# Two-layer bidirectional WKV network with shared and routed expert feed-forward

A Trainium2 kernel in raw Bass, and a series of changes to it. Each change is traced through the code, then its result is given.

The build appends instructions to five `Line` lists, one per engine, and every `put` or `Ring.start` returns a semaphore token that later entries may wait on; the lists are replayed by `Line.run` once the build is complete. For each layer, `fronts` advances the generators `wkv`, `front`, `route` and `tables` by `tasks.turn()`, while the shared expert is applied to sixteen 128-token tiles by `gu`, `hturn` and `down`. Weights arrive piece by piece in the two `ST` buffers, and `wsplit` divides each piece into float16 halves in `Whi` and `Wlo`. The routed blocks, 39 in layer 0 and 128 in layer 1, then gather token rows, run the same three steps and add their results to `Y` by indirect DMA. Rotating buffers are protected by stored tokens such as `xs["free"]`, `wt["free"]` and `st["done"]`, and shared PSUM banks by `Bank`.

## The inputs

The reference program's inputs, by name, type and shape:

~~~text
x: float32 [4, 512, 512]
fside_BxSxS_0: float32 [4, 512, 512]
cond_512: float32 [4, 128]
L0_cond_w: float32 [512]
L0_cond_u: float32 [512]
L0_ffn_rms_weight: float32 [512]
L0_ffn_router_w: float32 [512, 8]
L0_ffn_w_gate: float32 [8, 512, 256]
L0_ffn_w_up: float32 [8, 512, 256]
L0_ffn_w_down: float32 [8, 256, 512]
L0_ffn_sw_gate: float32 [512, 256]
L0_ffn_sw_up: float32 [512, 256]
L0_ffn_sw_down: float32 [256, 512]
L1_cond_w: float32 [512]
L1_cond_u: float32 [512]
L1_ffn_gate_w: float32 [32, 512]
L1_ffn_w1: float32 [32, 512, 352]
L1_ffn_w2: float32 [32, 352, 512]
L1_ffn_w3: float32 [32, 512, 352]
L1_ffn_sw1: float32 [512, 704]
L1_ffn_sw2: float32 [704, 512]
L1_ffn_sw3: float32 [512, 704]
~~~

## The kernel

This version passes the check below. Parts that the changes do not touch are left out, as marked.

~~~python
from contextlib import ExitStack
import concourse.bass as bass
from concourse import mybir
P = 128
T = 2048
D = 512
NT = T // P
ROWS = T + 512
CAP = 512
F32 = mybir.dt.float32
F16 = mybir.dt.float16
I32 = mybir.dt.int32
U32 = mybir.dt.uint32
ALU = mybir.AluOpType
ACT = mybir.ActivationFunctionType
AX_X = mybir.AxisListType.X
XS = 8.0
WS = 64.0
UN = 1.0 / (XS * WS)
LAYERS = (
    dict(E=8, K=2, F=256, NK=2, NB=39, W=3072),
    dict(E=32, K=6, F=352, NK=3, NB=128, W=4352),
)
WCH = (((0, 1024), (1024, 1024), (2048, 1024)), ((0, 1088), (1088, 1088), (2176, 1088), (3264, 1088)))
class Line:
    def __init__(self, sem):
        self.sem, self.n, self.todo, self.seen = sem, 0, [], {}
    def wait(self, after):
        for tok in after:
            if tok is None:
                continue
            sem, v = tok
            if self.seen.get(id(sem), 0) < v:
                self.seen[id(sem)] = v
                self.todo.append((0, sem, v))
    def put(self, fn, *after):
        self.wait(after)
        self.n += 1
        self.todo.append((1, fn, (self.sem, 1)))
        return self.sem, self.n
    def then(self, fn, *after):
        return self.put(fn, (self.sem, self.n) if self.n else None, *after)
    def run(self, eng):
        for kind, a, b in self.todo:
            if kind == 0:
                eng.wait_ge(a, b)
            elif kind == 2:
                a()
            else:
                a().then_inc(*b)
class Ring:
    def __init__(self, sems):
        self.sems, self.v = sems, [0] * len(sems)
    def start(self, line, slot, fn, *after):
        line.wait(after)
        self.v[slot] += 16
        line.todo.append((1, fn, (self.sems[slot], 16)))
        return self.sems[slot], self.v[slot]
class Bank:
    def __init__(self, t):
        self.t, self.tok, self.busy = t, None, False
    def take(self):
        while self.busy:
            yield
        self.busy = True
    def give(self, tok):
        self.tok, self.busy = tok, False
class Tasks:
    def __init__(self):
        self.live = []
    def start(self, gen):
        self.live.append(gen)
    def turn(self):
        for g in list(self.live):
            if next(g, self) is self:
                self.live.remove(g)
E30 = 10686474581524.463
def build(nc, xtok, fT, cst, svec, cond, rms, rout, gatew, W0, W1, Y1):
    with ExitStack() as ctx:
        ctx.enter_context(nc.allow_low_precision(reason="sums of at most 16 ones are exact in float16"))
        def sb(name, shape, dt=F32):
            return ctx.enter_context(nc.sbuf_tensor(name, shape, dt))
        def sem(name):
            return ctx.enter_context(nc.semaphore(name))
        def ring(name, n):
            return Ring([sem(f"{name}{i}") for i in range(n)])
        X = [nc.dram_tensor(f"xrows{l}", [ROWS, D + LAYERS[l]["E"]], F32, kind="Internal").ap() for l in range(2)]
        Y0 = nc.dram_tensor("y0rows", [ROWS, D], F32, kind="Internal").ap()
        Y = [Y0, Y1]
        psG = [[ctx.enter_context(nc.psum_tensor(f"psG{a}{c}", [P, 512], F32)) for c in range(2)] for a in range(2)]
        psX = ctx.enter_context(nc.psum_tensor("psX", [P, 512], F32))
        psH = ctx.enter_context(nc.psum_tensor("psH", [P, 512], F32))
        psO = [ctx.enter_context(nc.psum_tensor(f"psO{a}", [P, 512], F32)) for a in range(2)]
        C = sb("C", [P, 528])
# ... lines 95 to 107 left out
        ST = [sb(f"ST{i}", [P, 1088]) for i in range(2)]
        WK = [{n: sb(f"wk{n}{i}", [P, 512]) for n in ("K", "EK", "EU", "EKV", "NF", "DF")} for i in range(2)]
        RT = [sb(f"RT{i}", [P, 4, 512]) for i in range(2)]
        XT = [sb(f"XT{i}", [P, 512]) for i in range(4)]
        BS = sb("BS", [P, 512])
        XR = [sb(f"XR{i}", [P, 512]) for i in range(2)]
        HT32 = sb("HT32", [P, 512])
        cnd = HT32[:, :].rearrange("p (b k) -> p b k", b=4)
        sm = sb("sm", [P, NT, 4])
        XSp = [sb(f"XSp{i}", [P, 2, 512], F16) for i in range(4)]
        XG = [sb(f"XG{i}", [P, D + 32]) for i in range(3)]
        zero = XG[0]
        WSL = sb("WSL", [P, 8])
        jnk = sb("jnk", [P, 8])
        H32 = [sb(f"H32{i}", [P, 384]) for i in range(2)]
        HS = [sb(f"HS{i}", [P, 2, 384], F16) for i in range(2)]
        OB = [sb(f"OB{i}", [P, 512]) for i in range(4)]
        lg = sb("lg", [P, 4, 32])
        mx = sb("mx", [P, 4, 8])
        ix = sb("ix", [P, 4, 8], U32)
        ixf = sb("ixf", [P, 4, 8])
        ex = sb("ex", [P, 4, 32])
        et = sb("et", [P, 4, 8])
        s1 = sb("s1", [P, 4, 1])
        s2 = sb("s2", [P, 4, 1])
        OH = sb("OH", [P, 4 * 6 * 32])
        OT = sb("OT", [P, 4 * 6 * 32])
        mask = sb("mask", [P, 4, 32], F16)
        mred = sb("mred", [P, 32], F16)
        macc = [sb(f"macc{i}", [P, 32], F16) for i in range(5)]
        Wd = [sb(f"Wd{i}", [P, 4, 32]) for i in range(2)]
        posb = sb("posb", [P, 16 * 8])
        gq = sb("gq", [P, 96])
        gi = sb("gi", [P, 96], I32)
        gj = sb("gj", [P, 96])
        qa = sb("qa", [P, 96])
        ja = sb("ja", [P, 96])
        cn = sb("cn", [P, 4, 8])
        cni = sb("cni", [P, 8], I32)
        ebf = sb("ebf", [P, 39])
        ebi = gi[:, 48:87]
        ohB = sb("ohB", [P, 39, 8], F16)
        AB = [RT[1][:, i, :].bitcast(F16).rearrange("p (a r n) -> p a r n", a=2, r=4) for i in range(2)]
        AB1 = [Whi[:, 21760 + 1024 * i:22784 + 1024 * i].rearrange("p (a r n) -> p a r n", a=2, r=4) for i in range(2)]
        idf = U32f
        idt = OT[:, 0:128]
        idx = [sb("idx0", [P, 39], U32), posb[:, :].bitcast(U32)]
        pe, act, dve, pool, sp = (Line(sem(n)) for n in ("s_pe", "s_act", "s_dve", "s_pool", "s_sp"))
        s_c, s_z = ring("s_c", 1), ring("s_z", 1)
        r_k, r_x, r_st, r_g, r_o = ring("r_k", 2), ring("r_x", 4), ring("r_st", 2), ring("r_g", 3), ring("r_o", 4)
        r_y = ring("r_y", 4)
        r_xr = [ring("r_xr0", 2), ring("r_xr1", 2)]
        r_wd = [ring("r_wd0", 2), ring("r_wd1", 2)]
        V, A, G = nc.vector, nc.scalar, nc.gpsimd
        S = nc.sync
        for dst, src in ((C[:, :], cst), (sv[:, :], svec), (cnd[:, :, :], cond), (rmsb[:, :], rms),
                         (rw[0][:, :, :], rout), (rw[1][:, :, :], gatew)):
            t_c = s_c.start(sp, 0, lambda d=dst, s=src: S.dma_start(d, s))
        t_z = dve.put(lambda: V.memset(zero[:, :], 0.0))
        dve.put(lambda: V.memset(ones16[:, :], 1.0))
        dve.put(lambda: V.memset(ones[:, :], 1.0))
        t_half = dve.put(lambda: V.memset(half[:, :], -0.5))
        for h in H32:
            dve.put(lambda h=h: V.memset(h[:, :], 0.0))
        dve.put(lambda: V.tensor_copy(iota16[:, :], iota), t_c)
        t_c16 = dve.put(lambda: V.tensor_copy(U16[:, :], U32f))
        t = dve.then(lambda: V.tensor_reduce(cs[:, 0, 0:4], cnd[:, :, :], AX_X, ALU.add), t_c)
        t = act.put(lambda: A.activation(cs[:, 1, 0:4], cs[:, 0, 0:4], ACT.Exp, scale=-1.0), t)
# ... lines 176 to 187 left out
        def dummies():
            for k in range(4):
                rows = slice(T + P * k, T + P * k + P)
                for dst, w in ((X[0], D + 8), (X[1], D + 32), (Y[0], D), (Y[1], D)):
                    t = s_z.start(sp, 0, lambda d=dst, r=rows, w=w: S.dma_start(d[r, :], zero[:, 0:w]), t_z)
            t_dummy.append(t)
        wk = dict(n=0, half=0, done=0)
        wf = {}
        rt_ready, rt_free = {}, {(0, 0): [], (0, 1): []}
        def wkv(l, b, c, bank):
            n = wk["n"]
            wk["n"] += 1
            s = n % 2
            B = WK[s]
            k = B["K"]
            t_k = r_k.start(sp, s, lambda: S.dma_start(k[:, :], fT[c * P:c * P + P, b * 512:b * 512 + 512]),
                            wf.get(("k", n - 2)))
            u = sv[:, 8 + 4 * l + c:9 + 4 * l + c]
            dc = dec[:, l, c, b:b + 1].to_broadcast([P, 512])
            yield
            a0 = dve.put(lambda: V.tensor_scalar(B["EK"][:, :], k[:, :], 30.0, None, ALU.min), t_k, wf.get(("e", n - 2)))
            e1 = act.put(lambda: A.activation(B["EU"][:, :], k[:, :], ACT.Exp, bias=u), t_k, t_c, wf.get(("e", n - 2)))
            e0 = act.put(lambda: A.activation(B["EK"][:, :], B["EK"][:, :], ACT.Exp), a0)
            yield
            p0 = pool.put(lambda: G.tensor_tensor(B["EKV"][:, :], B["EK"][:, :], k[:, :], ALU.mult), e0, wf.get(("e", n - 2)))
            p1 = dve.put(lambda: V.scalar_tensor_tensor(out=B["EU"][:, :], in0=B["EU"][:, :], scalar=E30,
                                                        in1=B["EK"][:, :], op0=ALU.min, op1=ALU.subtract), e0, e1)
            p2 = pool.put(lambda: G.tensor_tensor(k[:, :], B["EU"][:, :], k[:, :], ALU.mult), p1, p0)
            yield
            while n >= 2 and ("d", n - 2) not in wf:
                yield
            dve.put(lambda: V.tensor_tensor_scan(B["DF"][:, :], dc, B["EK"][:, :], 0.0, ALU.mult, ALU.add), e0, t_dec, wf.get(("d", n - 2)))
            d1 = dve.then(lambda: V.tensor_tensor_scan(B["EK"][:, ::-1], dc, B["EK"][:, ::-1], 0.0, ALU.mult, ALU.add), p0)
            t1 = pool.put(lambda: G.tensor_tensor(B["DF"][:, :], B["DF"][:, :], B["EK"][:, :], ALU.add), d1)
            t2 = pool.put(lambda: G.tensor_tensor(B["DF"][:, :], B["DF"][:, :], B["EU"][:, :], ALU.add), t1)
            yield
            while n >= 2 and ("m", n - 2) not in wf:
                yield
            dve.put(lambda: V.tensor_tensor_scan(B["NF"][:, :], dc, B["EKV"][:, :], 0.0, ALU.mult, ALU.add), p0, wf.get(("m", n - 2)))
            d3 = dve.then(lambda: V.tensor_tensor_scan(B["EKV"][:, ::-1], dc, B["EKV"][:, ::-1], 0.0, ALU.mult, ALU.add))
            q0 = pool.put(lambda: G.tensor_tensor(B["NF"][:, :], B["NF"][:, :], B["EKV"][:, :], ALU.add), d3)
            q1 = pool.put(lambda: G.tensor_tensor(B["NF"][:, :], B["NF"][:, :], k[:, :], ALU.add), q0, p2)
            wf["k", n] = wf["e", n] = q1
            wk["half"] += 1
# ... lines 232 to 243 left out
            def tr():
                for q in range(4):
                    m = nc.tensor.transpose(bank.t[:, q * P:q * P + P], B["NF"][:, q * P:q * P + P], ident)
                return m
# ... lines 248 to 259 left out
        tile_xs, tile_x, lgt, xrow = {}, {}, {}, {}
        def load_x(l, i, *after):
            s = xt["n"] % len(XT)
            xt["n"] += 1
            src = (xtok if l == 0 else Y0)[i * P:i * P + P, :]
            tile_x[l, i] = (s, r_x.start(sp, s, lambda: S.dma_start(XT[s][:, :], src), xt["free"][s], *after))
        def front(l, i, bx, bl):
# ... lines 267 to 269 left out
            R = XR[o]
            rt = RT[b % 2][:, q, :]
            E = LAYERS[l]["E"]
# ... lines 273 to 298 left out
            def tr():
                for q in range(4):
                    m = nc.tensor.transpose(bx.t[:, q * P:q * P + P], R[:, q * P:q * P + P], ident)
                return m
# ... lines 303 to 316 left out
            def lgm():
                for q in range(4):
                    m = nc.tensor.matmul(bl.t[:, 0:E], HT32[:, q * P:q * P + P], rw[l][:, q, :],
                                         start=(q == 0), stop=(q == 3))
                return m
# ... lines 322 to 332 left out
        def bc(ap, shape):
            return ap.to_broadcast(shape)
        def route(l, b, bl):
            L = LAYERS[l]
            E, K = L["E"], L["K"]
# ... lines 338 to 376 left out
            if b == 0:
                n = dve.then(lambda: V.tensor_copy(macc[1][:, 0:E], mred[:, 0:E]), n, rb["mac"])
            else:
                n = dve.then(lambda: V.tensor_tensor(macc[b + 1][:, 0:E], macc[b][:, 0:E], mred[:, 0:E], ALU.add), n)
            def excl():
                for q in range(4):
                    outp = psl[:, q * E:q * E + E]
                    m = nc.tensor.matmul(outp, U16[:, :], mask[:, q, 0:E], start=True, stop=(q == 0 and b == 0))
                    for r in range(q):
                        m = nc.tensor.matmul(outp, ones16[:, :], mask[:, r, 0:E], start=False,
                                             stop=(r == q - 1 and b == 0))
                    if b:
                        m = nc.tensor.matmul(outp, ones16[:, :], macc[b][:, 0:E], start=False, stop=True)
                return m
            yield from bl.take()
            m = pe.put(excl, mk, n, t_c16, bl.tok)
            rb["mask"] = m
            rb["mac"] = m
            if l == 0:
                pb = posb[:, b * 32:b * 32 + 32]
                yield
                t = dve.then(lambda: V.tensor_copy(pb, psl[:, 0:32]), m)
                bl.give(t)
                rb["n", l] = b + 1
                return
            yield
            t = dve.then(lambda: V.tensor_tensor(
                ot, o, bc(psl[:, 0:4 * E].rearrange("p (q e) -> p q e", q=4).unsqueeze(2), [P, 4, K, E]), ALU.mult), m, a)
            bl.give(t)
            ks = slice(b * 4 * K, (b + 1) * 4 * K)
            t = dve.then(lambda: V.tensor_reduce(gq[:, ks].rearrange("p (q k) -> p q k", q=4), ot, AX_X, ALU.add), t)
# ... lines 408 to 413 left out
            t = dve.then(lambda: V.tensor_scalar(gj[:, ks], gq[:, ks], float(CAP), -1000.0, ALU.is_ge, ALU.mult), t)
            rb["slots"] = dve.then(lambda: V.tensor_tensor(qa[:, ks], qa[:, ks], gj[:, ks], ALU.add), t)
            yield
            yield from tables(1, bl, b)
        def split_slot(ks, t):
            t = dve.then(lambda: V.tensor_copy(gi[:, ks], gq[:, ks]), t)
            t = dve.then(lambda: V.tensor_single_scalar(gi[:, ks], gi[:, ks], 7, ALU.arith_shift_right), t)
            t = dve.then(lambda: V.tensor_copy(gj[:, ks], gi[:, ks]), t)
            return dve.then(lambda: V.scalar_tensor_tensor(out=qa[:, ks], in0=gj[:, ks], scalar=-128.0, in1=gq[:, ks],
                                                          op0=ALU.mult, op1=ALU.add), t)
        def starts0(bl):
            yield from bl.take()
            psl = bl.t
            m = pe.put(lambda: nc.tensor.matmul(psl[:, 0:8], ones16[:, :], macc[4][:, 0:8], start=True, stop=True),
                       bl.tok, rb["mac"], (dve.sem, dve.n))
            rb["mac"] = m
            t = dve.then(lambda: V.tensor_scalar(cni[:, :], psl[:, 0:8], 127.0, None, ALU.add), m)
            bl.give(t)
            yield
            t = dve.then(lambda: V.tensor_single_scalar(cni[:, :], cni[:, :], 7, ALU.arith_shift_right), t)
            t = dve.then(lambda: V.tensor_copy(cn[:, 0, :], cni[:, :]), t)
            t = dve.then(lambda: V.tensor_tensor_scan(cn[:, 1, :], ones[:, :], cn[:, 0, :], 0.0, ALU.mult, ALU.add), t)
            t = dve.then(lambda: V.tensor_tensor(cn[:, 2, :], cn[:, 1, :], cn[:, 0, :], ALU.subtract), t)
            t = dve.then(lambda: V.tensor_scalar(cn[:, 2, :], cn[:, 2, :], 128.0, None, ALU.mult), t)
            pv = posb[:, :].rearrange("p (i e) -> p i e", i=16)
            ov = OH[:, 0:256].rearrange("p (i k e) -> p i k e", i=16, k=2)
            t = dve.then(lambda: V.tensor_tensor(pv, pv, bc(cn[:, 2:3, :], [P, 16, 8]), ALU.add), t)
            t = dve.then(lambda: V.tensor_tensor(ov, ov, bc(pv.unsqueeze(2), [P, 16, 2, 8]), ALU.mult), t)
            ks = slice(0, 32)
            t = dve.then(lambda: V.tensor_reduce(gq[:, ks].rearrange("p (i k) -> p i k", i=16), ov, AX_X, ALU.add), t)
            t = split_slot(ks, t)
            rb["slots"] = dve.then(lambda: V.tensor_copy(ja[:, ks], gj[:, ks]), t)
            yield
            u = dve.then(lambda: V.tensor_tensor(ohB[:, :, :], bc(cn[:, 1:2, :], [P, 39, 8]),
                                                bc(iota[:, 0:39].unsqueeze(2), [P, 39, 8]), ALU.is_le))
            u = dve.then(lambda: V.tensor_reduce(ebf[:, :].unsqueeze(2), ohB[:, :, :], AX_X, ALU.add), u)
            u = dve.then(lambda: V.tensor_scalar(ebf[:, :], ebf[:, :], 7.0, None, ALU.min), u)
            dve.then(lambda: V.tensor_copy(ebi, ebf[:, :]), u)
            u = dve.then(lambda: V.tensor_tensor(ohB[:, :, :], bc(iota[:, 0:8].unsqueeze(1), [P, 39, 8]),
                                                bc(ebf[:, :].unsqueeze(2), [P, 39, 8]), ALU.is_equal), u)
            rb["experts"] = u
            yield from tables(0, bl)
        def tables(l, bl, b=None):
            L = LAYERS[l]
            K, NB = L["K"], L["NB"]
            A16, B16 = [v[:, 0] for v in rb["onehots"]], [v[:, 1] for v in rb["onehots"]]
            t = rb["slots"]
            free = [None, None]
            yield from bl.take()
            psl = bl.t
            g0, ng = (0, 8) if l == 0 else (b * K, K)
            for g in range(ng):
                s = g % 2
                for r in range(4):
                    n = 4 * (g0 + g) + r
                    i = n // K
                    dve.put(lambda s=s, r=r, n=n: V.tensor_scalar(A16[s][:, r, :], iota16[:, :], qa[:, n:n + 1], None,
                                                                  ALU.is_equal), t, free[s], *rb["ab"])
                    d = dve.put(lambda s=s, r=r, n=n, i=i: V.tensor_scalar(
                        B16[s][:, r, 0:NB], iota16[:, 0:NB], ja[:, n:n + 1], tid[:, i:i + 1], ALU.is_equal, ALU.mult))
                yield
                def mm(g=g, s=s):
                    for r in range(4):
                        m = nc.tensor.matmul(psl[:, 0:NB], A16[s][:, r, :], B16[s][:, r, 0:NB],
                                             start=(g == 0 and r == 0), stop=(g == ng - 1 and r == 3))
                    return m
                free[s] = pe.put(mm, d, bl.tok)
            rb["ab"] = [free[0], free[1]]
            m = rb["tab"] = free[s]
            yield
            if l == 1:
                if b == 0:
                    t = dve.then(lambda: V.tensor_copy(idf[:, :], psl[:, 0:NB]), m)
                else:
                    t = dve.then(lambda: V.tensor_tensor(idf[:, :], psl[:, 0:NB], idf[:, :], ALU.add), m)
                bl.give(t)
                rb["n", l] = b + 1
                if b < 3:
                    return
                src = idf[:, :]
            else:
                src = psl[:, 0:NB]
            u = dve.then(lambda: V.scalar_tensor_tensor(out=idt[:, 0:NB], in0=src, scalar=0.0,
                                                        in1=dconst[:, 0:NB], op0=ALU.is_equal, op1=ALU.mult), m)
            t = dve.then(lambda: V.scalar_tensor_tensor(out=idx[l][:, 0:NB], in0=src, scalar=-1.0,
                                                        in1=idt[:, 0:NB], op0=ALU.add, op1=ALU.add), u)
            if l == 0:
                bl.give(t)
            rb["table", l] = t
        wt = dict(n=0, free=[None] * 2, ahead=None)
        wq = []
        def wadd(src, dst, pieces, after, low, said):
            wq.extend((src, dst, p, after, low, said) for p in pieces)
        def wstep():
            now, wt["ahead"] = wt["ahead"], None
            if wq:
                src, dst, (c0, cw), after, low, said = wq.pop(0)
                s = wt["n"] % 2
                wt["n"] += 1
                t = r_st.start(sp, s, lambda: S.dma_start(ST[s][:, 0:cw], src[:, c0:c0 + cw]), wt["free"][s])
                wt["ahead"] = (s, t, dst + c0, cw, after, low, said)
            if now:
                wsplit(*now)
        def wsplit(s, t, at, cw, after, low, said):
            st_, hi, lo = ST[s][:, 0:cw], Whi[:, at:at + cw], Wlo[:, at:at + cw]
            if low == "pool":
                a = act.put(lambda: A.activation(st_, st_, ACT.Copy, scale=WS), t)
                a = act.put(lambda: A.copy(hi, st_), a, after)
                a = pool.put(lambda: G.tensor_tensor(lo, st_, hi, ALU.subtract), a, after)
            else:
                a = act.put(lambda: A.activation(hi, st_, ACT.Copy, scale=WS), t, after)
                a = dve.put(lambda: V.scalar_tensor_tensor(out=lo, in0=st_, scalar=WS, in1=hi,
                                                           op0=ALU.mult, op1=ALU.subtract), a, after)
            wt["free"][s] = a
            said(a)
        def wflush():
            while wq or wt["ahead"]:
                wstep()
        blocks = []
        st = dict(g=0, h=[None, None], hs=[None, None], o=[None, None], ob=[None] * 4, sg=None,
                  gf=[None, None], chain=[], last=None, xg=[None] * 3, px=None, ph=None, lo=0, ended=0)
        def gather(n):
            if n >= len(blocks) or blocks[n]["kind"] != "routed" or "g" in blocks[n]:
                return
            B = blocks[n]
# ... lines 539 to 547 left out
        def turn(n):
            if n >= len(blocks) or blocks[n]["kind"] != "routed":
                return
            B = blocks[n]
            l, s, j = B["l"], B["xg"], B["j"]
            w = WSL[:, n % 8:n % 8 + 1]
            def tr():
                for q in range(4):
                    m = nc.tensor.transpose(psX[:, q * P:q * P + P], XG[s][:, q * P:q * P + P], ident)
                return m
            m = pe.put(tr, B["g"], st["px"])
            if l == 0:
                u = dve.put(lambda: V.tensor_tensor_reduce(jnk[:, :], XG[s][:, D:D + 8], ohB[:, j, :], 1.0, 0.0,
                                                           ALU.mult, ALU.add, w), B["g"], st.get("u"))
            else:
                e = j // 4
                u = dve.put(lambda: V.tensor_copy(w, XG[s][:, D + e:D + e + 1]), B["g"])
            st["u"] = u
            B["u"] = u
            st["xg"][s] = (m, u)
            z = xs["n"] % len(XSp)
            xs["n"] += 1
            h = act.put(lambda: A.activation(XSp[z][:, 0, :], psX[:, :], ACT.Copy, scale=XS), m, xs["free"][z])
            lo = dve.put(lambda: V.scalar_tensor_tensor(out=XSp[z][:, 1, :], in0=psX[:, :], scalar=XS,
                                                        in1=XSp[z][:, 0, :], op0=ALU.mult, op1=ALU.subtract), h)
            st["px"] = lo
            B["xs"] = (z, lo)
        def gu(n):
            B = blocks[n]
            l = B["l"]
            F = LAYERS[l]["F"]
            z, t = B["xs"]
            a = n % 2
            hx = XSp[z]
            def mm():
                if B.get("reg"):
                    j = B["j"]
                    r = nc.tensor.value_load(ebi[0:1, j:j + 1], min_val=0, max_val=7)
                    B["rv"] = r
                    def w(half, off, n):
                        return half[:, bass.ds(r * 3072 + off, n)]
                else:
                    def w(half, off, n):
                        return half[:, B["w"] + off:B["w"] + off + n]
                B["wf"] = w
                if l == 0:
                    outs = [(psG[a][0][:, 0:512], 0, 512)]
                else:
                    outs = [(psG[a][0][:, 0:F], 0, F), (psG[a][1][:, 0:F], F, F)]
                for q in range(4):
                    off = q * 2 * F
                    for x, half in ((0, Whi), (0, Wlo), (1, Whi)):
                        first, last = q == 0 and x == 0 and half is Whi, q == 3 and x == 1
                        for o, c, nn in outs:
                            m = nc.tensor.matmul(o, hx[:, x, q * P:q * P + P], w(half, off + c, nn),
                                                 start=first, stop=last)
                return m
            m = pe.put(mm, t, st["gf"][a], *B["wt"])
            B["gu"] = m
            if B.get("endx", True):
                xs["free"][z] = m
            post.append(lambda: gu_ew(n, m))
        def gu_ew(n, m):
            B = blocks[n]
            l, a = B["l"], n % 2
            F = LAYERS[l]["F"]
            g, u = (psG[a][0][:, 0:F], psG[a][0][:, F:2 * F]) if l == 0 else (psG[a][0][:, 0:F], psG[a][1][:, 0:F])
            H = H32[a][:, 0:F]
            s = act.put(lambda: A.activation(H, g, ACT.Tanh, scale=0.5 * UN), m, st["h"][a])
            s = dve.put(lambda: V.scalar_tensor_tensor(out=H, in0=H, scalar=1.0, in1=g, op0=ALU.add, op1=ALU.mult), s)
            h = dve.put(lambda: V.scalar_tensor_tensor(out=H, in0=H, scalar=0.5 * XS * UN * UN, in1=u,
                                                       op0=ALU.mult, op1=ALU.mult), s)
            st["gf"][a] = h
            B["h"] = h
        def hturn(n):
            B = blocks[n]
            a = n % 2
            NK = LAYERS[B["l"]]["NK"]
            def tr():
                for q in range(NK):
                    m = nc.tensor.transpose(psH[:, q * P:q * P + P], H32[a][:, q * P:q * P + P], ident)
                return m
            m = pe.put(tr, B["h"], st["ph"])
            st["h"][a] = m
            post.append(lambda: hturn_ew(n, m))
        def hturn_ew(n, m):
            B = blocks[n]
            a = n % 2
            w = LAYERS[B["l"]]["NK"] * P
            h = act.put(lambda: A.copy(HS[a][:, 0, 0:w], psH[:, 0:w]), m, st["hs"][a])
            lo = dve.put(lambda: V.tensor_tensor(HS[a][:, 1, 0:w], psH[:, 0:w], HS[a][:, 0, 0:w], ALU.subtract), h)
            st["ph"] = lo
            B["hs"] = lo
        def down(n):
            B = blocks[n]
            l, a = B["l"], n % 2
            L = LAYERS[l]
            NK = L["NK"]
            o = B.get("bank", B["o"] % 2)
            off0 = 8 * L["F"]
            def mm():
                for q in range(NK):
                    for x, half in ((0, Whi), (0, Wlo), (1, Whi)):
                        m = nc.tensor.matmul(psO[o][:, :], HS[a][:, x, q * P:q * P + P],
                                             B["wf"](half, off0 + q * 512, 512),
                                             start=(q == 0 and x == 0 and half is Whi and B["first"]),
                                             stop=(q == NK - 1 and x == 1 and B["last"]))
                return m
            m = pe.put(mm, B["hs"], st["o"][o] if B["first"] else None)
            st["hs"][a] = m
            B["done"] = m
            st["done"] = m
            if B["last"]:
                post.append(lambda: down_ew(n, m))
        def down_ew(n, m):
            B = blocks[n]
            l = B["l"]
            o = B.get("bank", B["o"] % 2)
            k = B["o"] % 4
            if B["kind"] == "shared":
                s, _ = tile_x[l, B["i"]]
                i = B["i"]
# ... lines 670 to 672 left out
                w = r_y.start(sp, k, lambda: S.dma_start(Y[l][i * P:i * P + P, :], OB[k][:, :]), t)
                st["chain"].append(w)
                st["ended"] = i + 1
            else:
                j = B["j"]
                t = act.put(lambda: A.activation(OB[k][:, :], psO[o][:, :], ACT.Copy,
                                                 scale=WSL[:, n % 8:n % 8 + 1]), m, B["u"], st["ob"][k])
                if l == 0 or j % 4 == 0:
                    st["cur"] = st["chain"]
                    st["chain"] = []
                w = r_o.start(pool, k, lambda: G.indirect_dma_start(
                    out=Y[l][:, :], out_offset=bass.IndirectOffsetOnAxis(ap=idx[l][:, j:j + 1], axis=0),
                    in_=OB[k][:, :], in_offset=None, compute_op=ALU.add), t, *t_dummy, *st["cur"])
                st["chain"].append(w)
            st["o"][o] = t
            st["ob"][k] = w
        post = []
        def drain():
            while post:
                post.pop(0)()
        def step(n):
            gather(n + 3)
            turn(n + 1)
            gu(n)
            tasks.turn()
            drain()
            rest(n)
            drain()
        def rest(n):
            if n - 1 >= st["lo"]:
                hturn(n - 1)
            if n - 2 >= st["lo"]:
                down(n - 2)
        def flush():
            n = len(blocks)
            drain()
            hturn(n - 1)
            down(n - 2)
            drain()
            down(n - 1)
            drain()
            st["lo"] = n
        no = [0]
        def add(**kw):
            kw.setdefault("first", True)
            kw.setdefault("last", True)
            kw["o"] = no[0]
            if kw["last"]:
                no[0] += 1
            blocks.append(kw)
            return len(blocks) - 1
        tasks = Tasks()
        bX, bF, bL, bO = Bank(psX), Bank(psG[0][1]), Bank(psG[1][1]), Bank(psO[1])
        rb["ab"] = []
        rb["onehots"] = AB
        def fronts(l, wkvs, bw, bx, bl, done, xready, shared, weights, after_fronts):
            st["ended"] = 0
            xt["base"] = xt["n"]
            nf = ns = nr = nx = 0
            live = []
            routing = [None]
            rb["n", l] = 0
            fr["nbase", l] = 0
            tailed = False
            def counted(gen, what):
                yield from gen
                what[0] += 1
            fin = [0]
            t0 = fr["turned"]
            while ns < NT or not tailed or tasks.live:
                if wkvs and wk["n"] - wk["half"] < 2:
                    tasks.start(wkv(*wkvs.pop(0), bw))
                while nx < NT and nx < st["ended"] + 4 and nx <= nf + 2:
                    load_x(l, nx, *xready)
                    nx += 1
                if nf < nx and nf - (fr["turned"] - t0) < 2 and (l, nf // 4) in rt_ready:
                    tasks.start(counted(front(l, nf, bx, bl), fin))
                    nf += 1
                if nr < 4 and fin[0] >= 4 * nr + 4 and rb["n", l] == nr:
                    tasks.start(route(l, nr, bl))
                    nr += 1
                if not tailed and rb["n", l] == 4:
                    tasks.start(after_fronts())
                    tailed = True
                tasks.turn()
                drain()
                weights()
                if l == 0:
                    tasks.turn()
                if ns < NT and (l, ns) in tile_xs:
                    shared(ns)
                    ns += 1
        wsh, w0 = [], []
        wadd(W0[8], 7 * 3072, WCH[0], None, "pool", wsh.append)
        for e in range(7):
            wadd(W0[e], e * 3072, WCH[0], None, "pool", w0.append)
        cnt = [0]
        def weights0():
            if not t_dummy:
                dummies()
            cnt[0] += 1
            if cnt[0] % 2 == 0:
                wstep()
        def shared0(i):
            n = add(kind="shared", l=0, i=i, xs=tile_xs[0, i], w=7 * 3072, wt=[wsh[-1]])
            gu(n)
            rest(n)
            return 1
        def tail0():
            RTlast = [fr["base"]]
            rb["ab"] = RTlast
            yield from starts0(bL)
        fronts(0, [(0, b, c) for b in range(4) for c in range(4)], bX, bF, bL, None, [], shared0, weights0, tail0)
        flush()
        wadd(W0[7], 7 * 3072, WCH[0], st["done"], "pool", w0.append)
        wflush()
        rt_free[1, 1] = [fr["base"], rb["tab"]]
        base = len(blocks)
        rows = [xrow[0, 14], xrow[0, 15]] + wd_tok[0]
        for j in range(39):
            add(kind="routed", l=0, j=j, reg=True, ready=rb["table", 0], rows=rows, wt=[w0[-1], rb["experts"]])
        for n in (base, base + 1, base + 2):
            gather(n)
        st["px"] = bX.tok
        turn(base)
        todo = [(1, b, c) for b in range(2) for c in range(4)]
        for n in range(base, base + 39):
            if todo and wk["n"] - wk["half"] < 2:
                tasks.start(wkv(*todo.pop(0), bF))
            step(n)
        while tasks.live or todo:
            if todo and wk["n"] - wk["half"] < 2:
                tasks.start(wkv(*todo.pop(0), bF))
            tasks.turn()
        flush()
        end0 = st["done"]
        done0 = list(st["chain"])
        st["chain"] = []
        order = [32, 33] + list(range(32))
        slot = {e: (m % 5) * 4352 for m, e in enumerate(order)}
        wtok, last_use = {}, {}
        def load1(m, *pieces):
            e = order[m]
            after = end0 if m < 5 else last_use[order[m - 5]]
            wadd(W1[e], slot[e], [WCH[1][p] for p in pieces], after, "dve", lambda t: wtok.__setitem__(e, t))
        for m in range(5):
            load1(m, 0, 1, 2, 3)
        for _ in range(9):
            wstep()
        rb["onehots"] = AB1
        rb["ab"] = [end0]
        bX.tok = st["px"]
        bO.tok = st["o"][1]
        cnt = [0]
        def weights1():
            pass
        def shared1(i):
            for hf in range(2):
                n = add(kind="shared", l=1, i=i, xs=tile_xs[1, i], w=slot[32 + hf], wt=[wtok[32 + hf]], bank=0,
                        first=(hf == 0), last=(hf == 1), endx=(hf == 1))
                gu(n)
                tasks.turn()
                drain()
                rest(n)
                tasks.turn()
                drain()
            if i >= 1:
                wstep()
            return 0
        fronts(1, [(1, b, c) for b in (2, 3) for c in range(4)], bX, bX, bO, None, done0, shared1, weights1,
               lambda: iter(()))
        wflush()
        st["o"][1] = bO.tok
        st["px"] = bX.tok
        base = len(blocks)
        rows = [xrow[1, 14], xrow[1, 15]] + wd_tok[1]
        for j in range(128):
            add(kind="routed", l=1, j=j, ready=rb["table", 1], rows=rows, w=slot[j // 4])
        for n in (base, base + 1, base + 2):
            gather(n)
        turn(base)
        for g in range(128):
            n = base + g
            blocks[n]["wt"] = [wtok[g // 4]]
            step(n)
            if g == 2:
                last_use[32] = last_use[33] = blocks[base - 1]["done"]
            if g % 4 == 2 and g > 4:
                last_use[g // 4 - 1] = blocks[base + g - 3]["done"]
            if g == 3:
                load1(5, 0, 1, 2, 3)
                load1(6, 0, 1, 2, 3)
            if g % 4 == 3 and 7 <= 6 + g // 4 < 34:
                load1(6 + g // 4, 0, 1, 2, 3)
            if g >= 3:
                wstep()
            if g < 12:
                wstep()
        flush()
        last = [(r_o.sems[k], r_o.v[k]) for k in range(4)] + [(r_y.sems[k], r_y.v[k]) for k in range(4)]
        sp.wait(last)
        block = ctx.enter_context(nc.Block())
        @block.sync
        def _(eng):
            sp.run(eng)
        @block.gpsimd
        def _(eng):
            pool.run(eng)
        @block.scalar
        def _(eng):
            act.run(eng)
        @block.vector
        def _(eng):
            dve.run(eng)
        @block.tensor
        def _(eng):
            pe.run(eng)
def kernel(**inputs):
# ... lines 891 to 903 left out
    def cols(v):
        return v.reshape(4, 128).T
# ... lines 906 to 911 left out
    def pack(gate, up, downw, nk):
        e, _, F = gate.shape
        gu = np.concatenate([gate, up], axis=2).reshape(e, 4, 128, 2 * F).transpose(0, 2, 1, 3).reshape(e, 128, 8 * F)
        dp = np.zeros((e, nk * 128, 512), np.float32)
        dp[:, :F] = downw
        dp = dp.reshape(e, nk, 128, 512).transpose(0, 2, 1, 3).reshape(e, 128, nk * 512)
        return np.ascontiguousarray(np.concatenate([gu, dp], axis=2))
    W0 = pack(np.concatenate([f["L0_ffn_w_gate"], f["L0_ffn_sw_gate"][None]]),
              np.concatenate([f["L0_ffn_w_up"], f["L0_ffn_sw_up"][None]]),
              np.concatenate([f["L0_ffn_w_down"], f["L0_ffn_sw_down"][None]]), 2)
    def halves(a):
        return a.reshape(512, 2, 352).transpose(1, 0, 2)
# ... lines 924 to 928 left out
    for name, a in (("x", x), ("fT", fT), ("cst", cst), ("svec", svec), ("cond", cond), ("rms", rms),
                    ("rout", rout), ("gatew", gatew), ("W0", W0), ("W1", W1)):
        arrays[name] = a
        args.append(nc.dram_tensor(name, list(a.shape), mybir.dt.from_np(a.dtype), kind="ExternalInput").ap())
    out = nc.dram_tensor("out", [ROWS, D], F32, kind="ExternalOutput").ap()
# ... lines 934 to 937 left out
~~~

## The check

Each version is built for the chip and then run in the instruction-level simulator with its race detector on. The run must end, and the outputs must be finite and agree with the reference within bounds. A version can fail by a data race (a PSUM bank conflict among them), a semaphore race, a deadlock, NaN or inf, wrong values, a read of memory that it has not written, or a refusal by the build. The simulator fills memory that was never written with NaN and refuses most reads of bytes that still belong to an earlier tile.

## Change 1, to the kernel above

~~~diff
--- before.py
+++ after.py
@@ -725,7 +725,7 @@
         bX, bF, bL, bO = Bank(psX), Bank(psG[0][1]), Bank(psG[1][1]), Bank(psO[1])
         rb["ab"] = []
         rb["onehots"] = AB
-        def fronts(l, wkvs, bw, bx, bl, done, xready, shared, weights, after_fronts):
+        def fronts(l, wkvs, bw, bx, bl, done, xready, shared, weights, after_fronts, after_shared):
             st["ended"] = 0
             xt["base"] = xt["n"]
             nf = ns = nr = nx = 0
@@ -762,29 +762,33 @@
                 if ns < NT and (l, ns) in tile_xs:
                     shared(ns)
                     ns += 1
+                    if ns == NT:
+                        flush()
+                        after_shared()
         wsh, w0 = [], []
         wadd(W0[8], 7 * 3072, WCH[0], None, "pool", wsh.append)
         for e in range(7):
             wadd(W0[e], e * 3072, WCH[0], None, "pool", w0.append)
-        cnt = [0]
+        cnt = [0, 0]
         def weights0():
             if not t_dummy:
                 dummies()
             cnt[0] += 1
-            if cnt[0] % 2 == 0:
+            if cnt[0] % 2 == 0 or cnt[1]:
                 wstep()
         def shared0(i):
             n = add(kind="shared", l=0, i=i, xs=tile_xs[0, i], w=7 * 3072, wt=[wsh[-1]])
             gu(n)
             rest(n)
             return 1
+        def last0():
+            wadd(W0[7], 7 * 3072, WCH[0], st["done"], "pool", w0.append)
+            cnt[1] = 1
         def tail0():
             RTlast = [fr["base"]]
             rb["ab"] = RTlast
             yield from starts0(bL)
-        fronts(0, [(0, b, c) for b in range(4) for c in range(4)], bX, bF, bL, None, [], shared0, weights0, tail0)
-        flush()
-        wadd(W0[7], 7 * 3072, WCH[0], st["done"], "pool", w0.append)
+        fronts(0, [(0, b, c) for b in range(4) for c in range(4)], bX, bF, bL, None, [], shared0, weights0, tail0, last0)
         wflush()
         rt_free[1, 1] = [fr["base"], rb["tab"]]
         base = len(blocks)
@@ -811,13 +815,17 @@
         order = [32, 33] + list(range(32))
         slot = {e: (m % 5) * 4352 for m, e in enumerate(order)}
         wtok, last_use = {}, {}
+        parts = {}
+        def split_in(e, t):
+            wtok[e] = t
+            parts[e] = parts.get(e, 0) + 1
         def load1(m, *pieces):
             e = order[m]
             after = end0 if m < 5 else last_use[order[m - 5]]
-            wadd(W1[e], slot[e], [WCH[1][p] for p in pieces], after, "dve", lambda t: wtok.__setitem__(e, t))
+            wadd(W1[e], slot[e], [WCH[1][p] for p in pieces], after, "pool" if m < 5 else "dve", lambda t: split_in(e, t))
         for m in range(5):
             load1(m, 0, 1, 2, 3)
-        for _ in range(9):
+        for _ in range(2):
             wstep()
         rb["onehots"] = AB1
         rb["ab"] = [end0]
@@ -825,8 +833,12 @@
         bO.tok = st["o"][1]
         cnt = [0]
         def weights1():
-            pass
+            cnt[0] += 1
+            if cnt[0] <= 9 or cnt[0] % 3 == 0:
+                wstep()
         def shared1(i):
+            while parts.get(33, 0) < 4:
+                wstep()
             for hf in range(2):
                 n = add(kind="shared", l=1, i=i, xs=tile_xs[1, i], w=slot[32 + hf], wt=[wtok[32 + hf]], bank=0,
                         first=(hf == 0), last=(hf == 1), endx=(hf == 1))
@@ -840,8 +852,7 @@
                 wstep()
             return 0
         fronts(1, [(1, b, c) for b in (2, 3) for c in range(4)], bX, bX, bO, None, done0, shared1, weights1,
-               lambda: iter(()))
-        wflush()
+               lambda: iter(()), wflush)
         st["o"][1] = bO.tok
         st["px"] = bX.tok
         base = len(blocks)
~~~

The change moves layer 0's `flush` and the queuing of `W0[7]`, and layer 1's `wflush`, into `fronts` after the last shared tile, and spreads the first five layer 1 loads over `weights1` and `shared1`, split on Pool. Two things are to be checked: whether `W0[7]` enters `Whi` and `Wlo` only after the last shared matmul, and whether `wtok[33]` covers all four pieces when `shared1` reads it.

`shared0(15)` queues `gu(15)`, and its `rest` reaches `down(13)`. `flush()` then queues `down(14)` and `down(15)`, and `down` stores its token in `st["done"]`. `last0` runs after that and hands the token to `wadd`, so in `wsplit` the copy into `hi` and the Pool subtraction into `lo` both name it as `after`. The Trainium skill, "TensorE: Matmul & The Clock Gate", has matmuls complete in program order, so this one count covers the reads of all sixteen tiles in the slot at `7 * 3072`. `W0[7]` enters behind them.

`load1` queues four pieces per load, and `wstep` pops the oldest, so the pieces of 33 are splits five to eight. Each calls `split_in`, which replaces `wtok[33]` and counts `parts[33]`. All twenty pieces are queued before `fronts`, so the loop to four ends. `add` therefore stores the Pool token of the fourth piece. That subtraction waited for the copy into `hi`, and the earlier Pool splits stand ahead of it in the same count, so the token covers `Whi` and `Wlo`.

Verdict: it passes the check.

Result: the version passed the check.

## Change 2, to the kernel above

This one passes the check and is taken as given; a later change starts from it.

~~~diff
--- before.py
+++ after.py
@@ -757,8 +757,6 @@
                 tasks.turn()
                 drain()
                 weights()
-                if l == 0:
-                    tasks.turn()
                 if ns < NT and (l, ns) in tile_xs:
                     shared(ns)
                     ns += 1
~~~

## Change 3, on top of change 1

~~~diff
--- before.py
+++ after.py
@@ -822,7 +822,7 @@
         def load1(m, *pieces):
             e = order[m]
             after = end0 if m < 5 else last_use[order[m - 5]]
-            wadd(W1[e], slot[e], [WCH[1][p] for p in pieces], after, "pool" if m < 5 else "dve", lambda t: split_in(e, t))
+            wadd(W1[e], slot[e], [WCH[1][p] for p in pieces], after, "pool" if 2 <= m < 5 else "dve", lambda t: split_in(e, t))
         for m in range(5):
             load1(m, 0, 1, 2, 3)
         for _ in range(2):
~~~

The change has the first two layer 1 weight loads, those of `order` entries 32 and 33, split by the "dve" branch of `wsplit`, leaving the next three on "pool". Two things are to be checked: whether `wt["free"]` keeps each `ST` buffer until its last reader on either engine ends, and whether the DVE tokens in `wtok` cover every `Whi` and `Wlo` write that `shared1` reads.

Each `wstep` starts the load of piece j into `ST[s]`, s alternating, and then splits piece j - 1. The load waits on `wt["free"][s]`, set by the split of piece j - 2, the buffer's previous tenant. In the "dve" branch Activation reads `st_` to form `hi`, and the DVE subtraction waits for that token and reads `st_` last, so its token stands after both readers. In the "pool" branch the Pool subtraction is last after two Activation steps. A token carries its own semaphore, so the change of engine after the eighth piece leaves the wait exact.

`shared1` passes its loop when `parts[33]` is 4, and the queue is first in, first out, so all four pieces of 32 are split too. `wtok[32]` and `wtok[33]` are then the DVE tokens of the fourth pieces. The Trainium skill, "PSUM — Partial Sum Buffer", calls the VectorE queue strict FIFO, so each count covers the earlier writes to `Wlo`, and each of those waited for its write to `Whi`. `WS` is 64, a power of two, so both branches give equal halves.

Verdict: it passes the check.

Result: the version passed the check.

## Change 4, on top of change 2

~~~diff
--- before.py
+++ after.py
@@ -148,6 +148,7 @@
         ebi = gi[:, 48:87]
         ohB = sb("ohB", [P, 39, 8], F16)
         AB = [RT[1][:, i, :].bitcast(F16).rearrange("p (a r n) -> p a r n", a=2, r=4) for i in range(2)]
+        A16, B16 = [v[:, 0] for v in AB], [v[:, 1] for v in AB]
         AB1 = [Whi[:, 21760 + 1024 * i:22784 + 1024 * i].rearrange("p (a r n) -> p a r n", a=2, r=4) for i in range(2)]
         idf = U32f
         idt = OT[:, 0:128]
@@ -456,7 +457,6 @@
         def tables(l, bl, b=None):
             L = LAYERS[l]
             K, NB = L["K"], L["NB"]
-            A16, B16 = [v[:, 0] for v in rb["onehots"]], [v[:, 1] for v in rb["onehots"]]
             t = rb["slots"]
             free = [None, None]
             yield from bl.take()
@@ -817,7 +817,7 @@
             load1(m, 0, 1, 2, 3)
         for _ in range(9):
             wstep()
-        rb["onehots"] = AB1
+        A16[:], B16[:] = [v[:, 0] for v in AB1], [v[:, 1] for v in AB1]
         rb["ab"] = [end0]
         bX.tok = st["px"]
         bO.tok = st["o"][1]
~~~

The change builds `A16` and `B16` once in `build` from `AB`, and replaces their contents in place with views of `AB1` before layer 1, where `tables` formerly read `rb["onehots"]`. Two things are to be checked: whether layer 1's writes to `AB1` follow the last layer 0 use of that part of `Whi`, and whether the lambdas queued by layer 0's `tables` address `AB` when `Line.run` calls them.

In layer 1 every `A16` write names `*rb["ab"]`, which starts as `[end0]`, the last `down` of layer 0. `AB1` begins at column 21760, which is 5 * 4352, past the layer 1 weight slots. That place holds.

The lambdas in `tables` look up `A16[s]` and `B16[s]` when called, and `Line.run` calls them after the build. `A16[:], B16[:] = ...` alters those same lists, so layer 0's lambdas also address `AB1`, in `Whi`. In layer 0 the shared expert occupies columns 21504 to 24575, with its down weights from 21504 + 2048 = 23552. `B16[1]` begins at 23296, so its rows 2 and 3 write 39 columns each from 23552 and 23680.

`tail0` runs `tables` inside `fronts`, and `flush()` follows. `rest(15)` reached only `down(13)`, so `down(14)` and `down(15)` stand on PE behind the matmuls of `tables`, which wait for the one-hot writes in `d`. In those columns the last two shared tiles are multiplied by one-hots scaled by `tid` instead of down weights, and their rows of `Y0` are wrong.

Verdict: it gives wrong values.

Result: the version gave wrong values.

~~~text
output 0 (4, 512, 512): relative error 1.931e+00 (under 2e-2 is asked for); farthest at (3, 482, 18): 269.39178466796875 for 0.744665265083313
~~~
